# A change to a kernel

A Trainium2 kernel in raw Bass. Each change is traced through the code before it is run; then its result is given, and at the end why.

## The inputs

From the reference program:

~~~python
kernel_name = 'mk_xattn_ffn_d2_seqx_r4_8812b3'
~~~

The reference program's inputs, by name, type and shape:

~~~text
x: float32 [4, 512, 512]
ctx_1024: float32 [4, 512, 256]
L0_xattn_in_proj_w: float32 [512, 256]
L0_xattn_conv_w: float32 [512, 4]
L0_xattn_conv_b: float32 [512]
L0_xattn_x_proj_w: float32 [48, 512]
L0_xattn_dt_proj_w: float32 [512, 16]
L0_xattn_dt_proj_b: float32 [512]
L0_xattn_A_log: float32 [512, 16]
L0_xattn_D: float32 [512]
L0_ffn_router_w: float32 [512, 8]
L0_ffn_gate_w: float32 [8, 512, 512]
L0_ffn_up_w: float32 [8, 512, 512]
L0_ffn_down_w: float32 [8, 512, 512]
L0_ffn_shared_gate_w: float32 [512, 512]
L0_ffn_shared_up_w: float32 [512, 512]
L0_ffn_shared_down_w: float32 [512, 512]
L1_xattn_in_proj_w: float32 [512, 256]
L1_xattn_conv_w: float32 [512, 1, 4]
L1_xattn_conv_b: float32 [512]
L1_xattn_x_proj_w: float32 [48, 512]
L1_xattn_dt_proj_w: float32 [512, 16]
L1_xattn_dt_proj_b: float32 [512]
L1_xattn_A_log: float32 [512, 16]
L1_xattn_D: float32 [512]
L1_ffn_gate_w: float32 [8, 512]
L1_ffn_shared_gate_w: float32 [1, 512]
L1_ffn_shared_gate_up_w: float32 [2816, 512]
L1_ffn_shared_down_w: float32 [512, 1408]
L1_ffn_w13: float32 [8, 704, 512]
L1_ffn_w2: float32 [8, 512, 352]
~~~

## The kernel

This version passes the check below. Parts that the changes do not touch are left out, as marked.

~~~python
from contextlib import ExitStack
import concourse.bass as bass
from concourse import mybir
F32 = mybir.dt.float32
I32 = mybir.dt.int32
U32 = mybir.dt.uint32
ALU = mybir.AluOpType
ACT = mybir.ActivationFunctionType
AX = mybir.AxisListType.X
P = 128
B, L, D = 4, 512, 512
T = B * L // P
NJ = D // P
DC = 256 // P
NS, NR, NTAP = 16, 16, 4
E = 8
DK = D // P
FS = 1408
SUB, FSUB = 4, FS // 4
NCHUNK = FS // P
# ... lines 21 to 23 left out
        self.F = (512, 352)[k]
        self.choices = (1, 2)[k]
        self.chunks = [(f, min(P, self.F - f)) for f in range(0, self.F, P)]
# ... lines 27 to 29 left out
        self.NL = (E, E + 1)[k]
def at_least(eng, sem, n):
    if not (isinstance(n, int) and n <= 0):
        eng.wait_ge(sem, n)
def in_pairs(eng, n, body):
    body(0, 0)
    body(1, 1)
    with eng.Fori(1, n // 2 - 1) as i:
        body(i * 2, 0)
        body(i * 2 + 1, 1)
    body(n - 2, 0)
    body(n - 1, 1)
# ... lines 42 to 46 left out
class Chain:
    def __init__(self, eng, sem, per=0, turn=0, base=0):
        self.eng, self.sem, self.n, self.turn, self.per, self.base = eng, sem, 0, turn, per, base
# ... lines 50 to 55 left out
def program(nc, x, ctxT, mix, moe0, moe1, out):
    ctx = ExitStack()
    with ctx:
        def sb(name, shape, dt=F32):
            return ctx.enter_context(nc.sbuf_tensor(name, shape, dt))
        held = []
        def sem(name):
            held.append(nc.alloc_semaphore(name=name))
            return held[-1]
        def clear_semaphores():
            nc.all_engine_barrier()
            nc.clear_and_free_semaphores(held)
            nc.all_engine_barrier()
            held.clear()
        def dram(name, shape, dt=F32):
            return nc.dram_tensor(name, shape, dt, kind="Internal").ap()
        X = sb("X", [P, T, D])
        Y = sb("Y", [P, T, L])
        big = sb("big", [P, DK * 2 * FS + NCHUNK * D])
# ... lines 75 to 79 left out
        W = sb("W", [P, 12 * 512])
# ... lines 81 to 85 left out
        zb = [W[:, 512 * i:512 * (i + 1)] for i in range(2)]
        zth = [W[:, 1024 + 512 * i:1024 + 512 * (i + 1)] for i in range(2)]
        vb = [W[:, 2048 + 512 * i:2048 + 512 * (i + 1)] for i in range(4)]
        dtwT = sb("dtwT", [P, D])
        xds = sb("xds", [P, B, L])
        cw = sb("cw", [P, NJ, NTAP])
        cbias = sb("cbias", [P, NJ])
# ... lines 93 to 99 stand in the diff
        du = [wk(2), wk(3)]
        dBu = [wk(4), wk(5)]
# ... lines 102 to 108 stand in the diff
        zero = wk(0)
        slot = sb("slot", [P, 2, T], I32)
        wgt = sb("wgt", [P, 3, T])
        eid = sb("eid", [1, 40], I32)
        bank = [ctx.enter_context(nc.psum_tensor(f"bank{i}", [P, 512], F32)) for i in range(8)]
        bc_d = dram("bc_d", [2 * B, 32, L])
        sh_d = dram("sh_d", [T, P, D])
        moes = [Moe(0), Moe(1)]
# ... lines 117 to 119 left out
        def stage_setup():
            s_x, s_z, s_c, s_zero = sem("x_in"), sem("const_set"), sem("const_done"), sem("zeroed")
            with nc.Block() as block:
                @block.sync
                def _(sp):
                    sp.dma_start(X[:, :, :], x.rearrange("(t p) d -> p t d", p=P)).then_inc(s_x, 16)
                    sp.wait_ge(s_z, 2)
                    for k in range(2):
                        n = moes[k].tiles
                        sp.dma_start(xs_d[k].rearrange("(t p) d -> p t d", p=P),
                                     zero.unsqueeze(1).broadcast_to([P, n, D])).then_inc(s_zero, 16)
                    sp.wait_ge(s_x, 16)
                    sp.wait_ge(s_zero, 32)
                @block.gpsimd
                def _(pool):
                    nc.gpsimd.memset(ident[:, :], 0.0).then_inc(s_z, 1)
# ... lines 136 to 141 stand in the diff
                    pool.wait_ge(s_c, 1)
        def stage_proj(k):
            m = mix[k]
            n = f"p{k}_"
            w_in, ctx_in = sem(n + "weights_in"), sem(n + "ctx_in")
            xp_done, xpad_done, conv_done = sem(n + "xp_done"), sem(n + "xpad_done"), sem(n + "conv_done")
            th_done, u_done, xd_done, xds_done = sem(n + "th_done"), sem(n + "u_done"), sem(n + "xd_done"), sem(n + "xds_done")
            bc_out, chain, expa, pad0 = sem(n + "bc_out"), sem(n + "chain"), sem(n + "exp_a"), sem(n + "pad0")
            XP, XD = [bank[0], bank[1]], bank[2]
            with nc.Block() as block:
                @block.sync
                def _(sp):
                    sp.dma_start(winT, m["in_proj"].rearrange("(c p) e -> p c e", p=P)).then_inc(w_in, 16)
                    sp.dma_start(cx, ctxT.rearrange("b (c p) l -> p b c l", p=P)).then_inc(ctx_in, 16)
                    sp.dma_start(xprT, m["x_proj"].rearrange("(j p) r -> p j r", p=P)).then_inc(w_in, 16)
                    sp.wait_ge(pad0, 4)
                    sp.dma_start(dtwT[0:NR, :], m["dt_proj"]).then_inc(w_in, 16)
                    sp.dma_start(cw[:, :, :], m["conv_w"].rearrange("(j p) w -> p j w", p=P)).then_inc(w_in, 16)
# ... lines 160 to 168 left out
                def _(pe):
# ... lines 170 to 177 left out
                    def batch(b):
                        for j in range(NJ):
                            at_least(pe, xpad_done, b * NJ + j - 1)
                            for c in range(DC):
                                last = nc.tensor.matmul(XP[j % 2][:, :], winT[:, c, j * P:(j + 1) * P], cx[:, b, c, :],
# ... lines 183 to 189 left out
                def _(pool):
                    nc.gpsimd.memset(dtwT[:, :], 0.0).then_inc(pad0, 1)
                    nc.gpsimd.memset(xds[:, :, :], 0.0).then_inc(pad0, 1)
# ... lines 193 to 212 left out
                def _(dve):
# ... lines 214 to 222 left out
                    def batch(b):
# ... lines 224 to 228 left out
                        for j in range(NJ):
# ... lines 230 to 233 left out
                            for w in range(1, NTAP):
                                ins = nc.vector.scalar_tensor_tensor(cv[j % 2], xpad[j % 2][:, w:w + L], cw[:, j, w:w + 1],
# ... lines 236 to 238 left out
                            ins.then_inc(conv_done, 1)
# ... lines 240 to 244 left out
        def scan_stage(k, side, pair):
            n = f"s{k}_"
            B_in, C_in = [sem(n + f"B_in{c}") for c in range(4)], [sem(n + f"C_in{c}") for c in range(4)]
            dt_done, pre_read, t_done, sp_l = sem(n + "dt_done"), sem(n + "dt_read"), sem(n + "exp_done"), sem(n + "log_done")
            poly_done, delta_done, du_done = sem(n + "poly_done"), sem(n + "delta_done"), sem(n + "du_done")
            dA_done, dBu_done, scan_done, hC_done = sem(n + "dA_done"), sem(n + "dBu_done"), sem(n + "scan_done"), sem(n + "hC_done")
            sum_done, y_done, picked, tmp_done = sem(n + "sum_done"), sem(n + "y_done"), sem(n + "picked"), sem(n + "tmp_done")
            H, YS = bank[0:4], bank[4]
# ... lines 253 to 258 stand in the diff
                    if ring[(v - d) % sums] == ring[v]:
                        return d
            def nxt(b, j):
                if isinstance(b, int) and b * NJ + j == B * NJ - 1:
                    return None
                return (b, j + 1) if j < NJ - 1 else (b + 1, 0)
            def loads(sp):
                def chunk(b, c):
                    src = bc_d[b + k * B]
                    sp.dma_start(Bb[:, 4 * c:4 * c + 4, :], src[4 * c:4 * c + 4, :].partition_broadcast(P)).then_inc(B_in[c], 16)
                    sp.dma_start(Cb[:, 4 * c:4 * c + 4, :], src[NS + 4 * c:NS + 4 * c + 4, :].partition_broadcast(P)).then_inc(C_in[c], 16)
# ... lines 270 to 314 left out
            def scalar(act):
# ... lines 316 to 335 left out
                def batch(b):
                    for j in range(NJ):
                        for i in range(NS):
# ... lines 339 to 342 left out
                            nc.scalar.activation(H[i % 4][:, :], delta[j % 2], ACT.Exp,
                                                 scale=An[:, j, i:i + 1]).then_inc(dA_done, 1)
                            if y_at + 3 <= i <= y_at + 5 and nxt(b, j):
                                prep(*nxt(b, j), i - y_at - 3)
                            side.step("act", act, b, j * NS + i)
                in_batches(act, batch)
                side.after("act", act)
            def pool_du(pool, b, j):
                g = b * NJ + j
                pool.wait_ge(delta_done, g + 1)
# ... lines 353 to 358 stand in the diff
                            s = b * 64 + j * 16 + i
                            if j == 0 and i % 4 == 0:
# ... lines 361 to 366 stand in the diff
                                pool_du(pool, *nxt(b, j))
                            side.step("pool", pool, b, j * NS + i)
                in_batches(pool, batch)
                side.after("pool", pool)
            def dve_poly(dve, b, j):
                dve.wait_ge(sp_l, b * NJ + j + 1)
                nc.vector.scalar_tensor_tensor(poly, poly, 13.0 / 16.0, expo, ALU.add, ALU.mult).then_inc(poly_done, 1)
            def dve_pick(j):
                nc.vector.copy_predicated(logp, du[j % 2].bitcast(U32), poly).then_inc(picked, 1)
            def dve_delta(dve, b, j):
                dve.wait_ge(picked, b * NJ + j + 1)
                nc.vector.tensor_tensor(delta[j % 2], logp, delta[j % 2], ALU.add).then_inc(delta_done, 1)
            def dve_hC(dve, b, j, i):
# ... lines 380 to 384 left out
                if i % per == 0:
                    at_least(dve, sum_done, g * sums + v - before(v) + 1)
                    nc.vector.tensor_tensor(hC[ring[v]], H[i % 4][:, :], Cb[:, i, :], ALU.mult).then_inc(hC_done, 1)
                else:
                    at_least(dve, hC_done, s - 1)
                    nc.vector.tensor_tensor(hC[2], H[i % 4][:, :], Cb[:, i, :], ALU.mult).then_inc(tmp_done, 1)
                    dve.wait_ge(tmp_done, g * sums + v + 1)
                    dve.wait_ge(hC_done, s)
                    nc.vector.tensor_tensor(hC[ring[v]], hC[ring[v]], hC[2], ALU.add).then_inc(hC_done, 1)
            def dve_y(dve, b, j):
                g = b * NJ + j
                dve.wait_ge(sum_done, (g + 1) * sums)
                nc.vector.scalar_tensor_tensor(Y[:, g, :], Y[:, g, :], dsk[:, j:j + 1], YS[:, :],
                                               ALU.mult, ALU.add).then_inc(y_done, 1)
            def vector(dve):
                dve_poly(dve, 0, 0)
# ... lines 401 to 412 stand in the diff
                            dve.wait_ge(dBu_done, s + 1)
                            nc.vector.tensor_tensor_scan(H[i % 4][:, :], H[i % 4][:, :], dBu[i % 2], 0.0,
                                                         ALU.mult, ALU.add).then_inc(scan_done, 1)
                            if i:
                                dve_hC(dve, b, j, i - 1)
                            elif not start:
                                dve_hC(dve, *last_group, NS - 1)
                            if i == y_at and not (isinstance(b, int) and b * NJ + j == 0):
# ... lines 421 to 438 left out
        def stage_stats(name):
            chain, ve, sd, rs = sem(name + "chain"), sem(name + "var_eps"), sem(name + "sqrt"), sem(name + "rstd")
# ... lines 441 to 453 left out
                def _(act):
                    act.wait_ge(ve, 1)
                    nc.scalar.activation(rstdx[:, :, 0], rstd[:, :, 0], ACT.Sqrt).then_inc(sd, 1)
        def stage_gate(k):
            n = f"g{k}_"
            z_done, th_done, g_done, v_done = sem(n + "z_done"), sem(n + "th_done"), sem(n + "g_done"), sem(n + "v_done")
            tr_done, x_done = sem(n + "tr_done"), sem(n + "x_done")
            with nc.Block() as block:
# ... lines 462 to 482 left out
                def _(act):
                    def batch(b):
                        for j in range(NJ):
                            t = b * NJ + j
                            act.wait_ge(z_done, t + 1)
                            at_least(act, g_done, t - 1)
                            nc.scalar.activation(zth[j % 2], zb[j % 2], ACT.Tanh).then_inc(th_done, 1)
                    in_batches(act, batch)
                @block.tensor
                def _(pe):
                    def batch(b):
                        pe.wait_ge(v_done, (b + 1) * NJ)
                        for i in range(NJ):
                            t = b * NJ + i
                            at_least(pe, x_done, t - 1)
                            for j in range(NJ):
                                last = nc.tensor.transpose(bank[i % 2][:, j * P:(j + 1) * P], vb[j][:, i * P:(i + 1) * P], ident[:, :])
                            last.then_inc(tr_done, 1)
                    in_batches(pe, batch)
        xn = [wk(0), wk(1)]
        xT = [wk(2), wk(3)]
# ... lines 504 to 511 stand in the diff
            if k == 0:
                return [W[:, 2048 * i:2048 * (i + 1)].rearrange("p (c f) -> p c f", c=DK) for i in range(3)]
            R = W if q == 0 else Y[:, :, :].rearrange("p t l -> p (t l)")
            gu = R[:, 0:DK * 2 * F].rearrange("p (c f) -> p c f", c=DK)
            dn = R[:, DK * 2 * F:DK * 2 * F + 3 * D].rearrange("p (c n) -> p c n", c=3)
            return [gu[:, :, 0:F], gu[:, :, F:2 * F], dn]
        def expert_sems(n):
            names = ("xn_done xtr_done xT_done g_done u_done s_done h_done htr_done hT_done d_done yo_done "
                     "y_out lg_done lg_read chain").split()
            return {a: sem(n + a) for a in names}
        def pe_transpose_x(pe, S, t, q, xn_step=1):
            pe.wait_ge(S["xn_done"], (t + 1) * xn_step) if xn_step == 1 else pe.wait_ge(S["xn_in"][q], (t - q) * 8 + 16)
            at_least(pe, S["xT_done"], t)
            for c in range(DK):
                last = nc.tensor.transpose(TX[:, c * P:(c + 1) * P], xn[q][:, c * P:(c + 1) * P], ident[:, :])
            last.then_inc(S["xtr_done"], 1)
        def pe_logits(pe, S, t, q, NL):
            at_least(pe, S["lg_read"], t)
            for c in range(DK):
                last = nc.tensor.matmul(LGB[:, 0:NL], xT[q][:, c * P:(c + 1) * P], rw[:, c * NL:(c + 1) * NL],
                                        start=c == 0, stop=c == DK - 1)
            last.then_inc(S["lg_done"], 1)
        def act_copy_xT(act, S, t, q):
            act.wait_ge(S["xtr_done"], t + 1)
            at_least(act, S["u_done"], t - 1)
            nc.scalar.copy(xT[q], TX[:, :]).then_inc(S["xT_done"], 1)
        def act_tanh(act, S, t, q, F):
            act.wait_ge(S["g_done"], t + 1)
            at_least(act, S["htr_done"], t - 1)
            nc.scalar.activation(sg[q][:, 0:F], G_[q][:, 0:F], ACT.Tanh, scale=0.5).then_inc(S["s_done"], 1)
        def dve_h(dve, S, t, q, F):
            dve.wait_ge(S["s_done"], t + 1)
            nc.vector.scalar_tensor_tensor(sg[q][:, 0:F], sg[q][:, 0:F], 1.0, G_[q][:, 0:F], ALU.add,
                                           ALU.mult).then_inc(S["chain"], 1)
            dve.wait_ge(S["chain"], t + 1)
            dve.wait_ge(S["u_done"], t + 1)
            nc.vector.scalar_tensor_tensor(sg[q][:, 0:F], sg[q][:, 0:F], 0.5, U_[q][:, 0:F], ALU.mult,
                                           ALU.mult).then_inc(S["h_done"], 1)
        def pe_gate_up(pe, S, t, q, w, F):
            pe.wait_ge(S["xT_done"], t + 1)
            at_least(pe, S["h_done"], t - 1)
            for dst, wm, done in ((G_[q], w[0], "g_done"), (U_[q], w[1], "u_done")):
                if "w_in" in S:
                    pe.wait_ge(*S["w_in"](t, q, done))
                for c in range(DK):
                    last = nc.tensor.matmul(dst[:, 0:F], xT[q][:, c * P:(c + 1) * P], wm[:, c, :],
                                            start=c == 0, stop=c == DK - 1)
                last.then_inc(S[done], 1)
        def pe_down(pe, S, t, q, w, chunks):
            pe.wait_ge(S["h_done"], t + 1)
            at_least(pe, S["hT_done"], t)
            for c, (f0, fn) in enumerate(chunks):
                last = nc.tensor.transpose(TH[0:fn, c * P:(c + 1) * P], sg[q][:, f0:f0 + fn], ident[:, :])
# ... lines 565 to 569 left out
            for c, (f0, fn) in enumerate(chunks):
                last = nc.tensor.matmul(YD[:, :], hT[q][0:fn, c * P:(c + 1) * P], w[2][0:fn, c, :],
                                        start=c == 0, stop=c == len(chunks) - 1)
            last.then_inc(S["d_done"], 1)
        def act_copy_hT(act, S, t, q, chunks):
            act.wait_ge(S["htr_done"], t + 1)
# ... lines 576 to 578 left out
            ins = nc.scalar.copy(hT[q][:, 0:n], TH[:, 0:n])
            if len(full) < len(chunks):
                fn = chunks[-1][1]
                ins.then_inc(S["hT_part"], 1)
                ins = nc.scalar.copy(hT[q][0:fn, n:n + P], TH[0:fn, n:n + P])
                act.wait_ge(S["hT_part"], t + 1)
            ins.then_inc(S["hT_done"], 1)
        def act_copy_y(act, S, t, q):
            act.wait_ge(S["d_done"], t + 1)
            at_least(act, S["y_out"][q], (t - q) * 8)
            nc.scalar.copy(yo[q], YD[:, :]).then_inc(S["yo_done"], 1)
        def is_last(t, n):
# ... lines 591 to 661 stand in the diff
            w_in = sem("f1_weights_in")
            NL = E + 1
            yf = Y[:, :, :].rearrange("p t l -> p (t l)")
            hF = [yf[:, FS * q:FS * (q + 1)] for q in range(2)]
            hFT = [yf[:, FS * (2 + q):FS * (3 + q)] for q in range(2)]
            parts = [(0, 4), (4, 4), (8, 3)]
            with nc.Block() as block:
                @block.sync
                def _(sp):
                    sp.dma_start(rw[:, 0:DK * NL].rearrange("p (c e) -> p c e", c=DK), w["router"].rearrange("(c p) e -> p c e", p=P)).then_inc(w_in, 16)
                    sp.dma_start(sgu, w["shared_gate_up"].rearrange("(c p) f -> p c f", p=P)).then_inc(w_in, 16)
                    sp.dma_start(sdw, w["shared_down"].rearrange("(c p) n -> p c n", p=P)).then_inc(w_in, 16)
                    def body(t, q):
                        sp.wait_ge(S["yo_done"], t + 1)
                        sp.dma_start(sh_d[t], yo[q]).then_inc(S["y_out"][q], 16)
# ... lines 677 to 680 left out
                def _(dve):
                    def norm(t, q):
                        at_least(dve, S["xtr_done"], t - 1)
                        nc.vector.tensor_scalar(xn[q], X[:, t, :], mv[:, t, 0:1], rstd[:, t, 0:1],
                                                ALU.subtract, ALU.mult).then_inc(S["xn_done"], 1)
                    def body(t, q):
# ... lines 687 to 701 left out
                        nc.vector.tensor_copy(lg[:, t, 0:NL], LGB[:, 0:NL]).then_inc(S["lg_read"], 1)
# ... lines 703 to 705 left out
                    def copy_xT(t, q):
                        act.wait_ge(S["xtr_done"], t + 1)
                        at_least(act, S["lg_done"], t - 1)
                        nc.scalar.copy(xT[q], TX[:, :]).then_inc(S["xT_done"], 1)
# ... lines 710 to 772 left out
        def stage_route(k):
            M = moes[k]
# ... lines 775 to 800 left out
                def _(pool):
                    nc.gpsimd.iota(revi, pattern=[[0, T], [-1, E]], base=E, channel_multiplier=0).then_inc(io, 1)
                    nc.gpsimd.memset(ones, 1.0).then_inc(io, 1)
                    nc.gpsimd.memset(below, 1.0).then_inc(io, 1)
                    pool.wait_ge(io, 3)
                    nc.gpsimd.affine_select(out=below, in_=below, compare_op=ALU.is_gt, fill=0.0,
                                            base=0, pattern=[[1, P]], channel_multiplier=-1).then_inc(io, 1)
                    nc.gpsimd.iota(tili, pattern=[[1, NT], [0, E]], base=0, channel_multiplier=0).then_inc(io, 1)
                @block.tensor
                def _(pe):
                    pe.wait_ge(io, 5)
                    pe.wait_ge(pfx, 1)
                    nc.tensor.matmul(bank[0][:, 0:TE], below, ohs, start=True, stop=True)
                    nc.tensor.matmul(bank[1][:, 0:TE], ones, ohs, start=True, stop=True).then_inc(pfx, 1)
                @block.scalar
                def _(act):
                    act.wait_ge(ex, 1)
                    nc.scalar.activation(exb, exb, ACT.Exp).then_inc(ex, 1)
# ... lines 819 to 890 left out
            xn_done, sc_out, ex, ex2 = sem(n + "xn_done"), [sem(n + f"scattered{q}") for q in range(2)], sem(n + "exp"), sem(n + "sig")
# ... lines 892 to 895 left out
                    def body(t, q):
                        at_least(dve, sc_out[q], (t - q) * 8 * NC)
                        nc.vector.tensor_scalar(xn[q], X[:, t, :], mv[:, t, 0:1], scale[:, t, 0:1],
                                                ALU.subtract, ALU.mult).then_inc(xn_done, 1)
# ... lines 900 to 908 left out
                    def _(act):
                        nc.scalar.activation(wgt[:, 2, :], lg[:, :, E], ACT.Exp, scale=-1.0).then_inc(ex, 1)
# ... lines 911 to 921 left out
        def stage_experts(k, w):
            M = moes[k]
            N, F, chunks, NB = M.tiles, M.F, M.chunks, M.sets
            S = expert_sems(f"e{k}_")
            S["y_out"] = [sem(f"e{k}_y_out{q}") for q in range(2)]
# ... lines 927 to 938 left out
            with nc.Block() as block:
# ... lines 940 to 947 left out
                        sp.dma_start(WS[q][0], w["gate"][e].rearrange("(c p) f -> p c f", p=P)).then_inc(wsem["g"][q % NB], 16)
# ... lines 949 to 961 left out
                def _(pool):
                    def body(t, q):
                        pool.wait_ge(S["yo_done"], t + 1)
                        pool.dma_start(ys_v[t], yo[q]).then_inc(S["y_out"][q], 16)
                    in_pairs(pool, N, body)
                    for q in range(2):
                        pool.wait_ge(S["y_out"][q], 8 * N)
                @block.vector
                def _(dve):
                    in_pairs(dve, N, lambda t, q: dve_h(dve, S, t, q, F))
                @block.scalar
                def _(act):
                    def body(t, q):
# ... lines 975 to 987 left out
                def _(pe):
                    def body(t, q):
# ... lines 990 to 993 left out
                        pe_gate_up(pe, S, t, q, WS[q], F)
                        if not is_first(t):
                            pe_down(pe, S, t - 1, 1 - q, WS[1 - q], chunks)
                        if is_last(t, N):
                            pe_down(pe, S, t, q, WS[q], chunks)
                    in_pairs(pe, N, body)
        class Nothing:
            def before(self, name, eng):
# ... lines 1002 to 1009 stand in the diff
                self.per = self.N // B
                assert self.per * B == self.N and self.per % 2 == 0
                names = "xT_done xtr_done g_done s_done h1_done u_done h_done htr_done hT_done d_done yo_done y_out g_in u_in d_in"
                self.S = {a: sem(f"e{k}_" + a) for a in names.split()}
                self.x_in = [sem(f"e{k}_x_in{q}") for q in range(2)]
                self.xs = xs_d[k].rearrange("(t p) d -> t p d", p=P)
# ... lines 1016 to 1020 left out
            def step(self, name, eng, b, n):
                steps = NJ * NS
                for p in range(n * self.per * self.PIECES // steps, (n + 1) * self.per * self.PIECES // steps):
                    f = p // self.PIECES
                    {"sp": self.sync, "pe": self.tensor, "act": self.scalar, "dve": self.vector,
                     "pool": self.nothing}[name](eng, b * self.per + f, f % 2, p % self.PIECES)
            def nothing(self, eng, t, q, m):
                pass
            def before(self, name, eng):
# ... lines 1030 to 1038 left out
            def after(self, name, eng):
                for t in (self.N, self.N + 1):
                    for m in range(self.PIECES):
                        {"sp": self.sync, "pe": self.tensor, "act": self.scalar, "dve": self.vector,
                         "pool": self.nothing}[name](eng, t, t % 2, m)
                if name == "sp":
                    eng.wait_ge(self.S["y_out"], 16 * self.N)
# ... lines 1046 to 1053 left out
            def sync(self, sp, t, q, m):
                S, N = self.S, self.N
# ... lines 1056 to 1073 left out
            def tensor(self, pe, t, q, m):
                S, N = self.S, self.N
# ... lines 1076 to 1108 left out
            def copy_xT(self, act, t, q):
                act.wait_ge(self.S["xtr_done"], t + 1)
                at_least(act, self.S["u_done"], t - 1)
                nc.scalar.copy(self.xT[q], self.TB[:, :]).then_inc(self.S["xT_done"], 1)
            def scalar(self, act, t, q, m):
                S, N = self.S, self.N
# ... lines 1115 to 1128 left out
            def vector(self, dve, t, q, m):
                S, N = self.S, self.N
                if m == 9 and self.has(t, 0, N):
                    dve.wait_ge(S["s_done"], t + 1)
                    nc.vector.scalar_tensor_tensor(self.sg, self.sg, 1.0, self.G[:, :], ALU.add, ALU.mult).then_inc(S["h1_done"], 1)
# ... lines 1134 to 1136 left out
                    nc.vector.scalar_tensor_tensor(self.sg, self.sg, 0.5, self.U[:, :], ALU.mult, ALU.mult).then_inc(S["h_done"], 1)
        def stage_combine(k):
# ... lines 1139 to 1142 left out
            x_done, ch, o_out = sem(n + "x_done"), sem(n + "chain"), sem(n + "out")
            buf = [[W[:, 512 * (3 * q + i):512 * (3 * q + i + 1)] for i in range(3)] for q in range(2)]
            o_v = out.rearrange("(t p) d -> t p d", p=P)
            with nc.Block() as block:
# ... lines 1147 to 1159 left out
                def _(pool):
                    for t in range(T):
                        at_least(pool, x_done, t - 1)
                        for c in range(NC):
                            nc.gpsimd.indirect_dma_start(
                                out=buf[t % 2][1 + c], out_offset=None, in_=ys_d[k][:, :],
                                in_offset=bass.IndirectOffsetOnAxis(ap=slot[:, c, t:t + 1].bitcast(U32), axis=0)).then_inc(ga_in[t % 2], 16)
                @block.vector
                def _(dve):
                    link = Chain(dve, ch)
                    for t in range(T):
# ... lines 1171 to 1173 left out
                        if k == 0:
                            link(nc.vector.tensor_tensor(xt, xt, buf[q][0], ALU.add))
                            dve.wait_ge(ga_in[q], (t // 2 + 1) * 16)
                            nc.vector.tensor_tensor(xt, xt, buf[q][1], ALU.add).then_inc(x_done, 1)
                        else:
                            link(nc.vector.scalar_tensor_tensor(xt, buf[q][0], wgt[:, 2, t:t + 1], xt, ALU.mult, ALU.add))
                            dve.wait_ge(ga_in[q], (t // 2 + 1) * 32)
                            link(nc.vector.scalar_tensor_tensor(xt, buf[q][1], wgt[:, 0, t:t + 1], xt, ALU.mult, ALU.add))
# ... lines 1182 to 1192 stand in the diff
        stage_proj(1)
        scan_stage(1, Experts(0, moe0), pair=True)
        clear_semaphores()
        stage_combine(0)
        stage_stats("m1_")
        stage_gate(1)
        stage_stats("n1_")
        stage_shared1(moe1)
        clear_semaphores()
# ... lines 1202 to 1205 left out
        clear_semaphores()
def kernel(**inputs):
# ... lines 1208 to 1235 left out
    moe0 = {
# ... lines 1237 to 1242 left out
    F = w13.shape[2] // 2
# ... lines 1244 to 1254 left out
~~~

## The check

Each version is built for the chip and then run in the instruction-level simulator with its race detector on. The run must end, and the outputs must be finite and agree with the reference within bounds. A version can fail by a data race, a semaphore race, a deadlock, NaN or inf, wrong values, a read of memory that it has not written, or a refusal by the build. The simulator fills memory that was never written with NaN and refuses most reads of bytes that still belong to an earlier tile.

## Change 1, to the kernel above

~~~diff
--- before.py
+++ after.py
@@ -93,7 +93,7 @@
         dtb = sb("dtb", [P, NJ])
         dsk = sb("dsk", [P, NJ])
         An = sb("An", [P, NJ, NS])
-        work = sb("work", [P, 19 * 512])
+        work = sb("work", [P, 20 * 512])
         def wk(i):
             return work[:, 512 * i:512 * (i + 1)]
         delta = [wk(0), wk(1)]
@@ -102,7 +102,10 @@
         hC = [wk(6 + i) for i in range(3)]
         expo, logp, poly = wk(9), wk(10), wk(11)
         mv = sb("mv", [P, T, 2])
-        bst = wk(0)[:, 0:12].rearrange("p (q s) -> p q s", q=2)
+        bst = sb("bst", [P, 2, 6])
+        mvr = sb("mvr", [P, NJ, 2])
+        ve = sb("ve", [P, NJ])
+        powers = sb("powers", [P, 2])
         rstd = sb("rstd", [P, T, 1])
         rstdx = sb("rstdx", [P, T, 1])
         ident = sb("ident", [P, P])
@@ -136,6 +139,8 @@
                     nc.gpsimd.memset(zero, 0.0).then_inc(s_z, 1)
                     nc.gpsimd.memset(pbias[:, 0:1], -0.75 * 3.0 ** -0.5)
                     nc.gpsimd.memset(pbias[:, 1:2], 2.0 ** -7)
+                    nc.gpsimd.memset(powers[:, 0:1], 1e-5)
+                    nc.gpsimd.memset(powers[:, 1:2], -0.5)
                     pool.wait_ge(s_z, 2)
                     nc.gpsimd.affine_select(out=ident[:, :], in_=ident[:, :], compare_op=ALU.not_equal, fill=1.0,
                                             base=0, pattern=[[-1, P]], channel_multiplier=1).then_inc(s_c, 1)
@@ -253,6 +258,7 @@
             per = 2 if pair else 1
             sums = NS // per
             y_at = 2 if pair else 1
+            side.y_done = y_done
             ring = [i % 2 for i in range(sums)] if pair else [i % 3 for i in range(NS - 1)] + [1]
             def before(v):
                 for d in range(1, sums + 1):
@@ -353,6 +359,7 @@
                 nc.gpsimd.tensor_tensor(du[j % 2], delta[j % 2], Y[:, g, :], ALU.mult).then_inc(du_done, 1)
             def gpsimd(pool):
                 pool_du(pool, 0, 0)
+                side.before("pool", pool)
                 def batch(b):
                     for j in range(NJ):
                         for i in range(NS):
@@ -361,6 +368,7 @@
                                 pool.wait_ge(B_in[i // 4], (b + 1) * 16)
                             if i == 0:
                                 pool.wait_ge(du_done, b * NJ + j + 1)
+                            side.ahead("pool", pool, b, j * NS + i)
                             at_least(pool, scan_done, s - 1)
                             nc.gpsimd.tensor_tensor(dBu[i % 2], du[j % 2], Bb[:, i, :], ALU.mult).then_inc(dBu_done, 1)
                             if nxt(b, j) and i == 14:
@@ -401,12 +409,14 @@
                 dve.wait_ge(poly_done, 1)
                 dve_pick(0)
                 dve_delta(dve, 0, 0)
+                side.before("dve", dve)
                 def batch(b):
                     for j in range(NJ):
                         for i in range(NS):
                             s = b * 64 + j * 16 + i
                             start = isinstance(b, int) and s == 0
                             last_group = (b, j - 1) if j else (b - 1, NJ - 1)
+                            side.ahead("dve", dve, b, j * NS + i)
                             if i == 11 and nxt(b, j):
                                 dve.wait_ge(poly_done, b * NJ + j + 2)
                             dve.wait_ge(dA_done, s + 1)
@@ -504,8 +514,8 @@
         sg = [wk(4), wk(5)]
         hT = [wk(6), wk(7)]
         yo = [wk(8), xds[:, 0, :]]
-        lg = xds[:, 1, 0:T * (E + 1)].rearrange("p (t e) -> p t e", t=T)
-        rw = xds[:, 1, T * (E + 1):(T + DK) * (E + 1)]
+        lg = sb("lg", [P, T, E + 1])
+        rw = sb("rw", [P, DK * (E + 1)])
         G_, U_, TX, TH, YD, LGB = [bank[0], bank[2]], [bank[1], bank[3]], bank[4], bank[5], bank[6], bank[7]
         def wset(k, q):
             F = moes[k].F
@@ -591,71 +601,6 @@
             return isinstance(t, int) and t == n - 1
         def is_first(t):
             return isinstance(t, int) and t == 0
-        def stage_shared0(w):
-            S = expert_sems("f0_")
-            S["y_out"] = [sem(f"f0_y_out{q}") for q in range(2)]
-            w_in = sem("f0_weights_in")
-            W0 = wset(0, 0)
-            F, chunks, NL = 512, moes[0].chunks, E
-            with nc.Block() as block:
-                @block.sync
-                def _(sp):
-                    sp.dma_start(rw[:, 0:DK * NL].rearrange("p (c e) -> p c e", c=DK), w["router"].rearrange("(c p) e -> p c e", p=P)).then_inc(w_in, 16)
-                    for i, name in enumerate(("shared_gate", "shared_up", "shared_down")):
-                        sp.dma_start(W0[i], w[name].rearrange("(c p) f -> p c f", p=P)).then_inc(w_in, 16)
-                    def body(t, q):
-                        sp.wait_ge(S["yo_done"], t + 1)
-                        sp.dma_start(sh_d[t], yo[q]).then_inc(S["y_out"][q], 16)
-                    in_pairs(sp, T, body)
-                    for q in range(2):
-                        sp.wait_ge(S["y_out"][q], 8 * T)
-                @block.vector
-                def _(dve):
-                    def norm(t, q):
-                        at_least(dve, S["xtr_done"], t - 1)
-                        nc.vector.tensor_scalar(xn[q], X[:, t, :], mv[:, t, 0:1], rstd[:, t, 0:1],
-                                                ALU.subtract, ALU.mult).then_inc(S["xn_done"], 1)
-                    def body(t, q):
-                        if is_first(t):
-                            norm(0, 0)
-                            norm(1, 1)
-                        if not (isinstance(t, int) and t >= T - 2):
-                            norm(t + 2, q)
-                        dve.wait_ge(S["lg_done"], t + 1)
-                        nc.vector.tensor_copy(lg[:, t, 0:NL], LGB[:, 0:NL]).then_inc(S["lg_read"], 1)
-                        dve_h(dve, S, t, q, F)
-                    in_pairs(dve, T, body)
-                @block.scalar
-                def _(act):
-                    def body(t, q):
-                        if is_first(t):
-                            act_copy_xT(act, S, 0, 0)
-                        if not is_last(t, T):
-                            act_copy_xT(act, S, t + 1, 1 - q)
-                        act_tanh(act, S, t, q, F)
-                        if not is_first(t):
-                            act_copy_hT(act, S, t - 1, 1 - q, chunks)
-                            act_copy_y(act, S, t - 1, 1 - q)
-                        if is_last(t, T):
-                            act_copy_hT(act, S, t, q, chunks)
-                            act_copy_y(act, S, t, q)
-                    in_pairs(act, T, body)
-                @block.tensor
-                def _(pe):
-                    pe.wait_ge(w_in, 64)
-                    def body(t, q):
-                        if is_first(t):
-                            pe_transpose_x(pe, S, 0, 0)
-                        if not is_last(t, T):
-                            pe_transpose_x(pe, S, t + 1, 1 - q)
-                        pe.wait_ge(S["xT_done"], t + 1)
-                        pe_logits(pe, S, t, q, NL)
-                        pe_gate_up(pe, S, t, q, W0, F)
-                        if not is_first(t):
-                            pe_down(pe, S, t - 1, 1 - q, W0, chunks)
-                        if is_last(t, T):
-                            pe_down(pe, S, t, q, W0, chunks)
-                    in_pairs(pe, T, body)
         def stage_shared1(w):
             S = expert_sems("f1_")
             S["y_out"] = [sem(f"f1_y_out{q}") for q in range(2)]
@@ -1002,8 +947,245 @@
                 pass
             def step(self, name, eng, b, n):
                 pass
-            after = before
-        class Experts:
+            ahead, after = step, before
+        class Shared(Nothing):
+            START, FRAME, PIECES = 15, 14, 64
+            ADD, ROUND = (8, 9, 11, 12), (7, 8, 10, 11)
+            def __init__(self, w):
+                self.w = w
+                made_by = {"dve": "z_done zg_done v_done x_done st_done mv_done xn_done h1_done h_done lg_read",
+                           "act": "zt_done xT_done s_done hT_done yo_done",
+                           "pe": "vtr_done xtr_done g_done u_done lg_done htr_done d_done",
+                           "pool": "ve_done rstd_done", "sp": "y_out"}
+                self.made_by = {e: v.split() for e, v in made_by.items()}
+                self.S = {a: sem("sh_" + a) for v in self.made_by.values() for a in v}
+                self.w_in = sem("sh_weights_in")
+                self.W0 = wset(0, 0)
+                self.G, self.U, self.TB = bank[5], bank[6], bank[7]
+                self.xn, self.xT, self.sg, self.hT = wk(12), [wk(13), wk(14)], wk(15), wk(16)
+                self.zth, self.yo = self.xn, self.sg
+                self.v = [wk(17), wk(18), wk(19), big[:, 2 * NS * L:2 * NS * L + 512]]
+            def past(self, eng, name, n):
+                eng.wait_ge(self.S[name], n + 1)
+            def before(self, name, eng):
+                for a in self.made_by[name]:
+                    eng.sem_inc(self.S[a], 1)
+                if name == "sp":
+                    eng.dma_start(rw[:, 0:DK * E].rearrange("p (c e) -> p c e", c=DK),
+                                  self.w["router"].rearrange("(c p) e -> p c e", p=P)).then_inc(self.w_in, 16)
+                    for i, m in enumerate(("shared_gate", "shared_up", "shared_down")):
+                        eng.dma_start(self.W0[i], self.w[m].rearrange("(c p) f -> p c f", p=P)).then_inc(self.w_in, 16)
+            def pieces(self, n):
+                span = NJ * NS - self.START
+                k = n - self.START
+                return [divmod(p, self.FRAME) for p in range(k * self.PIECES // span, (k + 1) * self.PIECES // span)] if k >= 0 else []
+            def step(self, name, eng, b, n):
+                last = isinstance(b, int) and b == B
+                if not last or n < NS:
+                    self.gate(name, eng, b, *divmod(n, NS))
+                if isinstance(b, int) and b == 0:
+                    return
+                t0 = b * NJ - NJ
+                run = {"sp": self.sync, "pe": self.tensor, "act": self.scalar, "dve": self.vector, "pool": self.gpsimd}[name]
+                run(eng, b, t0, n, [])
+                run(eng, b, t0, None, self.pieces(n))
+            def ahead(self, name, eng, b, n):
+                if isinstance(b, int) and b == 0:
+                    return
+                t0 = b * NJ - NJ
+                at = self.pieces(n)
+                if name == "dve":
+                    if n == self.ADD[0] + 1:
+                        self.past(eng, "x_done", t0 + 1)
+                    if n == self.ADD[0] + 2:
+                        self.past(eng, "st_done", t0 + 1)
+                    for r, m in at:
+                        if m == 2 and r < NJ - 1:
+                            self.past(eng, "st_done", t0 + r + 2)
+                        if m == 1 and r:
+                            self.past(eng, "lg_done", t0 + r)
+                if name == "pool":
+                    if n == self.ADD[0] + 4:
+                        self.past(eng, "ve_done", t0 + 1)
+                    for r, m in at:
+                        if m == 4 and r < NJ - 1:
+                            self.past(eng, "ve_done", t0 + r + 2)
+            def after(self, name, eng):
+                for n in range(NJ * NS):
+                    self.ahead(name, eng, B, n)
+                    self.step(name, eng, B, n)
+                if name == "sp":
+                    self.past(eng, "y_out", 16 * T)
+            def gate(self, name, eng, b, j, i):
+                first = isinstance(b, int) and b == 0
+                if first and j == 0:
+                    return
+                g, v = b * NJ + (j - 1), self.v[(j - 1) % NJ]
+                i -= 3 if j else 0
+                if name == "dve" and i == 2:
+                    self.past(eng, "vtr_done", b * NJ if j else b * NJ - NJ)
+                    nc.vector.tensor_scalar(v, X[:, g, :], mv[:, g, 0:1], rstdx[:, g, 0:1],
+                                            ALU.subtract, ALU.mult).then_inc(self.S["z_done"], 1)
+                if name == "act" and i == 5:
+                    self.past(eng, "z_done", g + 1)
+                    self.past(eng, "zg_done", g)
+                    if not first:
+                        self.past(eng, "xtr_done", b * NJ - NJ + (j + 1 if j else 0))
+                    nc.scalar.activation(self.zth, v, ACT.Tanh).then_inc(self.S["zt_done"], 1)
+                if name == "dve" and i == 5:
+                    self.past(eng, "zt_done", g + 1)
+                    nc.vector.scalar_tensor_tensor(v, self.zth, 1.0, v, ALU.add, ALU.mult).then_inc(self.S["zg_done"], 1)
+                if name == "dve" and i == 6:
+                    eng.wait_ge(self.y_done, g + 1)
+                    self.past(eng, "zg_done", g + 1)
+                    nc.vector.tensor_tensor(v, v, Y[:, g, :], ALU.mult).then_inc(self.S["v_done"], 1)
+            def bn(self, r, X_t):
+                nc.vector.bn_stats(bst[:, r % 2, :], X_t).then_inc(self.S["st_done"], 1)
+            def vector(self, dve, b, t0, n, at):
+                S, past = self.S, self.past
+                banks = [self.G, self.U, self.TB, self.G]
+                for r in range(NJ):
+                    if n == self.ADD[r]:
+                        past(dve, "vtr_done", t0 + r + 1)
+                        nc.vector.tensor_tensor(X[:, t0 + r, :], X[:, t0 + r, :], banks[r][:, :], ALU.add).then_inc(S["x_done"], 1)
+                if n == self.ADD[0] + 1:
+                    self.bn(0, X[:, t0, :])
+                if n == self.ADD[0] + 2:
+                    nc.vector.bn_aggr(mvr[:, 0, :], bst[:, 0, :]).then_inc(S["mv_done"], 1)
+                if n == self.ADD[0] + 5:
+                    self.norm(dve, b, t0, 0)
+                for r, m in at:
+                    if r < NJ - 1:
+                        if m == 0:
+                            self.bn(r + 1, X[:, t0 + (r + 1), :])
+                        if m == 2:
+                            nc.vector.bn_aggr(mvr[:, r + 1, :], bst[:, (r + 1) % 2, :]).then_inc(S["mv_done"], 1)
+                        if m == 5:
+                            self.norm(dve, b, t0, r + 1)
+                    if r < NJ:
+                        if m == 9:
+                            past(dve, "s_done", t0 + r + 1)
+                            nc.vector.scalar_tensor_tensor(self.sg, self.sg, 1.0, self.G[:, :], ALU.add, ALU.mult).then_inc(S["h1_done"], 1)
+                        if m == 11:
+                            past(dve, "h1_done", t0 + r + 1)
+                            past(dve, "u_done", t0 + r + 1)
+                            nc.vector.scalar_tensor_tensor(self.sg, self.sg, 0.5, self.U[:, :], ALU.mult, ALU.mult).then_inc(S["h_done"], 1)
+                    if m == 1 and r:
+                        nc.vector.tensor_copy(lg[:, t0 + (r - 1), 0:E], self.G[:, 0:E]).then_inc(S["lg_read"], 1)
+            def norm(self, dve, b, t0, r):
+                self.past(dve, "rstd_done", t0 + r + 1)
+                self.past(dve, "xtr_done", t0 + r)
+                gates = max(r - 1, 0) if not (isinstance(b, int) and b == B) else 0
+                self.past(dve, "zg_done", b * NJ + gates)
+                nc.vector.tensor_scalar(self.xn, X[:, t0 + r, :], mvr[:, r, 0:1], rstd[:, t0 + r, 0:1],
+                                        ALU.subtract, ALU.mult).then_inc(self.S["xn_done"], 1)
+            def gpsimd(self, pool, b, t0, n, at):
+                def root(r, second):
+                    if not second:
+                        self.past(pool, "mv_done", t0 + r + 1)
+                        nc.gpsimd.tensor_tensor(ve[:, r:r + 1], mvr[:, r, 1:2], powers[:, 0:1], ALU.add).then_inc(self.S["ve_done"], 1)
+                    else:
+                        nc.gpsimd.tensor_copy(mv[:, t0 + r, 0:1], mvr[:, r, 0:1])
+                        nc.gpsimd.tensor_tensor(rstd[:, t0 + r, 0:1], ve[:, r:r + 1], powers[:, 1:2], ALU.pow).then_inc(self.S["rstd_done"], 1)
+                if n in (self.ADD[0] + 3, self.ADD[0] + 4):
+                    root(0, n == self.ADD[0] + 4)
+                for r, m in at:
+                    if r < NJ - 1 and m in (2, 4):
+                        root(r + 1, m == 4)
+            def transpose(self, dst, src, done):
+                for c in range(DK):
+                    last = nc.tensor.transpose(dst[:, c * P:(c + 1) * P], src[:, c * P:(c + 1) * P], ident[:, :])
+                last.then_inc(self.S[done], 1)
+            def product(self, dst, at, w, c, done):
+                ins = nc.tensor.matmul(dst[:, :], at[:, c * P:(c + 1) * P], w[:, c, :], start=c == 0, stop=c == DK - 1)
+                if c == DK - 1:
+                    ins.then_inc(self.S[done], 1)
+            def tensor(self, pe, b, t0, n, at):
+                S, past = self.S, self.past
+                for r, (dst, free, count) in enumerate(((self.G, "lg_read", 0), (self.U, "hT_done", 0),
+                                                        (self.TB, "yo_done", 0), (self.G, "x_done", 1))):
+                    if n == self.ROUND[r]:
+                        if r == 0:
+                            past(pe, "v_done", b * NJ)
+                        past(pe, free, t0 + count)
+                        for j in range(NJ):
+                            last = nc.tensor.transpose(dst[:, j * P:(j + 1) * P], self.v[j][:, r * P:(r + 1) * P], ident[:, :])
+                        last.then_inc(S["vtr_done"], 1)
+                if n == self.START - 1:
+                    past(pe, "xn_done", t0 + 1)
+                    past(pe, "x_done", t0 + NJ)
+                    self.transpose(self.TB, self.xn, "xtr_done")
+                for r, m in at:
+                    if m == 0 and r:
+                        past(pe, "h_done", t0 + r)
+                        self.transpose(self.U, self.sg, "htr_done")
+                    if r < NJ:
+                        if m == 1:
+                            pe.wait_ge(self.w_in, 64)
+                            past(pe, "xT_done", t0 + r + 1)
+                        if m == 1 and r:
+                            past(pe, "lg_read", t0 + r)
+                        if 1 <= m <= 4:
+                            self.product(self.G, self.xT[r % 2], self.W0[0], m - 1, "g_done")
+                        if m == 6 and r:
+                            past(pe, "hT_done", t0 + r)
+                        if 6 <= m <= 9:
+                            self.product(self.U, self.xT[r % 2], self.W0[1], m - 6, "u_done")
+                        if m == 11:
+                            past(pe, "h1_done", t0 + r + 1)
+                            for c in range(DK):
+                                last = nc.tensor.matmul(self.G[:, 0:E], self.xT[r % 2][:, c * P:(c + 1) * P],
+                                                        rw[:, c * E:(c + 1) * E], start=c == 0, stop=c == DK - 1)
+                            last.then_inc(S["lg_done"], 1)
+                    if m == 6 and r < NJ - 1:
+                        past(pe, "xn_done", t0 + r + 2)
+                        if r > 1:
+                            past(pe, "yo_done", t0 + r - 1)
+                        self.transpose(self.TB, self.xn, "xtr_done")
+                    d0 = 10 if r < NJ else 4
+                    if d0 <= m < d0 + DK and r:
+                        if m == d0:
+                            past(pe, "hT_done", t0 + r)
+                            past(pe, "xT_done", t0 + min(r + 2, NJ))
+                            past(pe, "yo_done", t0 + r - 1)
+                        self.product(self.TB, self.hT, self.W0[2], m - d0, "d_done")
+            def scalar(self, act, b, t0, n, at):
+                S, past = self.S, self.past
+                def copy_xT(r):
+                    past(act, "xtr_done", t0 + r + 1)
+                    past(act, "lg_done", t0 + max(r - 1, 0))
+                    nc.scalar.copy(self.xT[r % 2], self.TB[:, :]).then_inc(S["xT_done"], 1)
+                def copy_y(r):
+                    past(act, "d_done", t0 + r + 1)
+                    past(act, "htr_done", t0 + min(r + 2, NJ))
+                    nc.scalar.copy(self.yo, self.TB[:, :]).then_inc(S["yo_done"], 1)
+                if n == self.START + 1:
+                    copy_xT(0)
+                for r, m in at:
+                    if m == 3 and 2 <= r < NJ:
+                        copy_y(r - 2)
+                    if (m == 5 if r < NJ else m == 2) and r:
+                        past(act, "htr_done", t0 + r)
+                        past(act, "d_done", t0 + r - 1)
+                        nc.scalar.copy(self.hT, self.U[:, :]).then_inc(S["hT_done"], 1)
+                    if m == 8 and r < NJ:
+                        past(act, "g_done", t0 + r + 1)
+                        past(act, "htr_done", t0 + r)
+                        act.wait_ge(S["y_out"], (t0 + max(r - 1, 0)) * 16 + 1)
+                        nc.scalar.activation(self.sg, self.G[:, :], ACT.Tanh, scale=0.5).then_inc(S["s_done"], 1)
+                    if m == 10 and r < NJ - 1:
+                        copy_xT(r + 1)
+                    if r == NJ and m == 1:
+                        copy_y(NJ - 2)
+                    if r == NJ and m == 7:
+                        act.wait_ge(S["y_out"], (t0 + NJ - 1) * 16 + 1)
+                        copy_y(NJ - 1)
+            def sync(self, sp, b, t0, n, at):
+                for r, m in at:
+                    for tile in ([r - 2] if m == 5 and 2 <= r else []) + ([NJ - 1] if r == NJ and m == 7 else []):
+                        self.past(sp, "yo_done", t0 + tile + 1)
+                        sp.dma_start(sh_d[t0 + tile], self.yo).then_inc(self.S["y_out"], 16)
+        class Experts(Nothing):
             PIECES = 14
             def __init__(self, k, w):
                 self.k, self.w, self.N = k, w, moes[k].tiles
@@ -1182,11 +1364,10 @@
                             nc.vector.scalar_tensor_tensor(xt, buf[q][2], wgt[:, 1, t:t + 1], xt, ALU.mult, ALU.add).then_inc(x_done, 1)
         stage_setup()
         stage_proj(0)
-        scan_stage(0, Nothing(), pair=False)
         stage_stats("m0_")
-        stage_gate(0)
-        stage_stats("n0_")
-        stage_shared0(moe0)
+        clear_semaphores()
+        scan_stage(0, Shared(moe0), pair=False)
+        clear_semaphores()
         stage_route(0)
         stage_scatter(0)
         clear_semaphores()
~~~

### Trace

1. The hunks in order.
 - `work` goes from 19 to 20 slots of 512 floats. `bst` leaves `wk(0)`. `mvr`, `ve` and `powers` are new.
 - Setup gains two Pool memsets of `powers`.
 - `side.y_done = y_done` is set in the scan.
 - `side.before` and `side.ahead` calls are added on pool and dve.
 - `lg` and `rw` leave `xds` for their own tensors.
 - `stage_shared0` goes, with its own waits.
 - `Nothing` gains `ahead`. `Shared` is new: banks 5, 6, 7, `wk(12..19)`, the end of `big`, `W`, `X`, `mv`, `rstd`, and 22 semaphores. `Experts` now inherits from `Nothing`.
 - The main sequence puts stats m0 first, then a clear, then scan 0 with `Shared`, then a clear. `stage_gate(0)` and the n0 stats go.

2. Space, per partition. X 32768, Y 32768, big 16896*4 = 67584, W 24576, dtwT 2048, xds 8192 and work 40960 sum to 208896. Printed small tensors: cw 64, cbias, dtb and dsk 48, An 256, mv 128, bst 48, mvr 32, ve 16, powers 8, rstd and rstdx 128, ident 512, slot 128, wgt 192, eid 160, lg 576, rw 144, which is 2440. The total is 211336 against about 212,800 (about 208 KiB), so about 1,500 remain. Declarations in the left-out lines are not countable, so this stays a small risk.

3. Does `self.v[3]` fit? `big[:, 2 * NS * L:2 * NS * L + 512]` is 16384 to 16896, and `big` has 16896 floats, so it ends exactly at the edge. `Bb` and `Cb` need 16384 floats together; their placement is left out. `wk(19)` is the new slot. `wk(12..18)` lie above `poly = wk(11)`.

4. Initial credits. `before` does `eng.sem_inc(self.S[a], 1)` and `past` waits for n+1, so n = 0 is met once the maker has run `before`. The dve and pool calls are in the diff; the act, pe and sp calls are in left-out lines. `y_out` holds 1 before its DMAs. The Trainium skill's DMA page asks for 0 at first DMA use and multiples of 16. Can a partial count meet a wait? Act waits for `(t0+max(r-1,0))*16+1`. At r=2 that is t0+1 complete DMAs plus the credit, and the DMAs issued by then are exactly t0+1. One DMA at most is in flight at each such wait, so only its full 16 satisfies it. The numbers hold, but the nonzero start departs from the rule.

5. Gate. For group g = b*4+j-1 with j>=1, z is at n=16j+5, and tanh and zg at 16j+8. v is at 16j+9. With j=0 these are n=2, 5, 5, 6. z reads `mv` and `rstdx` from the m0 stats. Act waits `z_done`; zg waits `zt_done`; v waits `y_done` g+1 and `zg_done`. In-place `v` is thus ordered on every hop. Reuse of `v` waits for `past(vtr_done, b*NJ)`; those transposes are at n=7 to 11, before n=21. For j=0, `v[3]` waits for b*NJ-NJ, the previous round. At b=B the gate runs for n<16, enough for tile 15.

6. `zth` and `xn` share `wk(12)`. Pieces run p = floor(64k/49), k = n-15. Norm 0 is at n=13, norm 1 (p=5) at n=19, norm 2 (p=19) at n=30, norm 3 (p=33) at n=41. Their transposes are at n=14, 20, 31, 41. Tanh for j=1, 2, 3 is at n=24, 40, 56 and waits `xtr_done` for t0+2, t0+3, t0+4, each already issued. Norm 2 waits for zg of one group (n=24), norm 3 for two (n=40). At b=B `gates` is 0 and the wait is for 16 groups. Neither data nor a cycle fails here.

7. V transposes. Rounds at n=7, 8, 10, 11 go to G, U, TB, G. The first waits `v_done` past b*NJ, produced at dve n=6. Frees are `lg_read` t0, `hT_done` t0, `yo_done` t0, and for the second G `x_done` t0+1. Adds follow at n=8, 9, 11, 12 behind `vtr_done`. PE at n=14 waits `x_done` t0+4 before writing TB, and all later writes of G and U follow it on PE. No two engines meet in these banks. Each add has one PSUM input.

8. Is `bn(1)` at n=15 ordered after its add at n=9? DVE does not wait on `x_done` there, and same-engine read-after-write needs a semaphore. In the loop, `dve.wait_ge(dBu_done, s + 1)` at n=15 follows Pool's `at_least(pool, scan_done, s - 1)`, so the scan of n=13 has completed, and on DVE's strict FIFO so have adds at 9, 11, 12. In the tail there is no scan: n=9 waits `x_done` t0+1, n=10 waits `st_done` of `bn(0)`, issued after the add of tile 1. Adds 2 and 3 are covered by the `st_done` wait of `bn(1)` at m=2, before `bn(2)`. Closed by `self.past(eng, "st_done", t0 + r + 2)`.

9. Statistics. `bn_aggr` is behind the `ahead` wait on `st_done`; m=0 and m=2 never share a step, as a step has at most two consecutive pieces. Pool waits `mv_done`, writes `ve`, waits `ve_done` in `ahead`, then writes `mv` and `rstd`. Norm waits `rstd_done`. Pool overwrites `mv[t0+r]` only after z of that tile was read, since `mv_done` follows it on DVE. `powers` is written in setup. All Pool operands are in SBUF and on matching partitions. Whether GpSimd `tensor_tensor` takes `ALU.pow` the Trainium skill does not say.

10. FFN frame, r=1. m=0: htr after `h_done`. m=1: G after `lg_read`. m=5: hT copy after htr and `d_done` t0. m=6: U after `hT_done`, and xtr 2 into TB. m=10: xT copy, then d into TB after `xT_done` t0+3. m=11: logits into G after `h1_done`. For r=2, xtr 3 waits `yo_done` t0+1, and y of tile 0 was copied at m=3. For r=4, y 2 at m=1, d 3 at m=4 to 7 after `yo_done` t0+3, and y 3 at m=7. Accumulation groups left open across pieces sit alone in their banks.

11. `sg` is also `yo`. Copy of y(r-2) at m=3 waits htr t0+r, so h of tile r-1 has been read. The DMA goes at m=5, and tanh at m=8 waits for it. Last: `copy_y(3)` waits `(t0+3)*16+1`, tile 2's DMA at m=5; the next batch's tanh waits for t0 full DMAs. `after` waits 16*16+1.

12. Deadlock. DVE step n needs Pool's `dBu` n, issued before Pool's step n; Pool's step n needs at most DVE step n. zg needs act's step n, which follows act's `dA` n. Norm at n=13 needs Pool's step 12, which needs nothing later than DVE step 11. No cycle shows.

13. Removed stages. The n0 stats supplied `mv` and `rstd`; Pool now writes both for all 16 tiles. `lg` is copied at m=1 of frames 1 to 4, so all 16 tiles. `sh_d` is written for all. `W0` and `rw` load behind `w_in` 64, four DMAs. For `Experts`, the new `before` calls for dve and pool enter a body that is left out, and `ahead` is empty.

14. Weighing. No printed access lacks an ordering and no wait exceeds its increments. The riskiest new access is `bn(1)` reading `X` without its own wait; the `dBu_done` and `scan_done` chain closes it in the loop, the `st_done` wait in the tail. Remaining doubts are `pow` on Pool, the about 1,500 spare bytes, and the credit on a DMA semaphore. The forecast is a pass.

Verdict before the run: it passes the check (chance of passing: 77 in 100).

### Result

The version passed the check.

## Why change 1 passed

A near version failed with a data race:

~~~text
RaceCondition: Single-core race (core 0)
WRITE(work) without proper synchronization with prior op READ(work) which is PE instruction #673, but this WRITE is only synchronized with PE instructions through #672.
Prior Instruction I-1807 :  PE Matmult wait:S[sh_x_done]>=17 out=[dt.float32@bank7_set:[[512, 128], [1, 128]]] in=[dt.float32@ident_set:[[128, 128], [1, 128]], dt.float32@work_set+6144:[[10240, 128], [1, 128]]] start_tensor_calc=True stop_tensor_calc=True is_transpose=True tile_size=(128, 128) tile_position=(0, 0) 
[cut]
~~~

From that version to this one:

~~~diff
--- before.py
+++ after.py
@@ -1075,5 +1075,7 @@
             def norm(self, dve, b, t0, r):
                 self.past(dve, "rstd_done", t0 + r + 1)
-                self.past(dve, "zg_done", b * NJ + max(r - 1, 0))
+                self.past(dve, "xtr_done", t0 + r)
+                gates = max(r - 1, 0) if not (isinstance(b, int) and b == B) else 0
+                self.past(dve, "zg_done", b * NJ + gates)
                 nc.vector.tensor_scalar(self.xn, X[:, t0 + r, :], mvr[:, r, 0:1], rstd[:, t0 + r, 0:1],
                                         ALU.subtract, ALU.mult).then_inc(self.S["xn_done"], 1)
~~~

The easiest place to break was the single buffer `self.xn` (`wk(12)`). DVE's `norm` writes it and PE's `self.transpose(self.TB, self.xn, "xtr_done")` reads it. `norm` keeps this right with `self.past(dve, "xtr_done", t0 + r)`: tile r is not written until the transpose of tile r-1 has counted.

The near version lacked that line. Its message names a PE transpose into bank 7 from `work_set+6144` (12 * 512, so `wk(12)`) with `S[sh_x_done]>=17`. Only `past(pe, "x_done", t0 + NJ)` gives 17, with t0 = 12, so this is `after`, b = B. The unnamed write is likely `norm` for r = 1.

Inside the loop a longer chain covered r = 1. ACT's `copy_xT(0)` at n = 16 waits `xtr_done`, its later `dA_done` increments follow it, and DVE waits `dve.wait_ge(dA_done, s + 1)` before n = 19. The tail runs no scan, so that chain is gone.

The same edit caps `gates` at 0 for b = B. The old `b * NJ + max(r - 1, 0)` gives 17 at r = 2, a wait for 18, while one credit plus 16 gates reach 17. That would hang (not run). The deciding rule, that a write needs a wait covering another engine's earlier read, comes from the message.

The trace in hindsight. The forecast was right, but no step closed the access that actually broke nearby. Step 6 found the shared `wk(12)` and the `gates` value at b = B, yet ended "Neither data nor a cycle fails here" without quoting the `xtr_done` wait in `norm`. Step 14 ranked `bn(1)` as riskiest instead. Step 8 used the right method there, separating loop from tail.

False: step 1, "22 semaphores". `made_by` holds 10 + 5 + 7 + 2 + 1 = 25 names, and `sh_weights_in` makes 26.

The result settles, for this build and simulator, `ALU.pow` on Pool, the fit in SBUF, and the credit on `y_out`; it settles neither `ALU.pow` nor the credit for a chip. Steps 2, 3, 4 and 13 rested partly on left-out lines.

To carry over. When side work interleaved with a main loop also runs in a drain after it, check each reused buffer again in the drain, where the main loop's waits are gone, and check that each wait count there can still be reached.
